# A change to a kernel

A Trainium2 kernel in raw Bass. Each change is traced through the code before it is run; then its result is given, and at the end why.

## The inputs

The reference program's inputs, by name, type and shape:

~~~text
r_gnn_feature: float32 [2048, 128]
ids: int32 [2048, 33]
tbl_0: float32 [1250, 128]
tbl_1: float32 [1250, 128]
tbl_2: float32 [1250, 128]
tbl_3: float32 [1250, 128]
tbl_4: float32 [12500, 128]
tbl_5: float32 [12500, 128]
tbl_6: float32 [1000, 128]
tbl_7: float32 [125000, 128]
tbl_8: float32 [1250, 128]
tbl_9: float32 [12500, 128]
tbl_10: float32 [12500, 128]
tbl_11: float32 [12500, 128]
tbl_12: float32 [1000, 128]
tbl_13: float32 [1250, 128]
tbl_14: float32 [12500, 128]
tbl_15: float32 [1250, 128]
tbl_16: float32 [1000, 128]
tbl_17: float32 [1000, 128]
tbl_18: float32 [1000, 128]
tbl_19: float32 [1000, 128]
tbl_20: float32 [12500, 128]
tbl_21: float32 [1250, 128]
tbl_22: float32 [12500, 128]
tbl_23: float32 [1000, 128]
tbl_24: float32 [1000, 128]
tbl_25: float32 [1250, 128]
tbl_26: float32 [1250, 128]
tbl_27: float32 [1250, 128]
tbl_28: float32 [1250, 128]
tbl_29: float32 [1000, 128]
tbl_30: float32 [1250, 128]
tbl_31: float32 [1250, 128]
tbl_32: float32 [1000, 128]
W_top1: float32 [384, 512]
b_top1: float32 [512]
W_top2: float32 [512, 256]
b_top2: float32 [256]
W_top3: float32 [256, 1]
L0_rec_attn_W: float32 [128, 128]
L0_rec_attn_b: float32 [128]
~~~

## The kernel

This version passes the check below. Parts that the changes do not touch are left out, as marked.

~~~python
from contextlib import ExitStack
import concourse.bass as bass
from concourse import mybir
F32 = mybir.dt.float32
BF16 = mybir.dt.bfloat16
I32 = mybir.dt.int32
ALU = mybir.AluOpType
ACT = mybir.ActivationFunctionType
AX = mybir.AxisListType
P = 128
B, F, D = 2048, 33, 128
TILE = P
TILES = B // TILE
Q = 4
QCOLS = P // Q
STEPS = QCOLS
# ... lines 17 to 23 stand in the diff
FM = F - 1
PAIRS = F * SHIFTS
HALF = PAIRS // 2
STEP_COLS = Q * PAIRS
BANK = 512
UNITS = P // Q
PAIRED = 2
HALVES = 2
WAVES = PAIRED * HALVES
HIGH_STEPS = 3 * R // 2
ROWS = P // 2
PER_ROWS = Q // 2
SLOTS = 2 * PAIRED
SUM_BEHIND = 2
RING = 3
# ... lines 39 to 52 stand in the diff
    order = []
    for blk in range(BLOCKS):
        order += [(1, blk, c) for c in range(L1)]
# ... lines 56 to 59 left out
TOWER = tower_order()
MIXES_AFTER = {(1, 0, 3): 1, (2, 0, 0): 1,
               (2, 1, 0): 2, (2, 1, 1): 2, (1, 2, 3): 1, (3, 1, 0): 1, (2, 2, 0): 2}
assert sum(MIXES_AFTER.values()) == MIX_BEHIND
def late_mixes(n):
    first = ALL_CHUNKS - MIX_BEHIND + sum(MIXES_AFTER.get(bank, 0) for bank in TOWER[:n])
# ... lines 66 to 69 left out
def high_slot(k, j):
    return R // 2 * k + j if j < R // 2 else R // 2 + j
def positive(engine, semaphore, count):
# ... lines 73 to 90 stand in the diff
        def psum(name, shape, dt=F32):
            return ctx.enter_context(nc.psum_tensor(name, shape, dt))
        def sem(name):
            return ctx.enter_context(nc.semaphore(name))
# ... lines 95 to 115 stand in the diff
        low = sb("low", [P, SLOTS, PAIRS])
        high = sb("high", [P, HIGH_STEPS, PAIRED, PAIRS])
        sign_col = [sb(f"sign_col{i}", [P, R, PAIRED, QCOLS]) for i in range(2)]
# ... lines 119 to 124 left out
        folded = sb("folded", [P, FM, FM])
        w_rows = sb("w_rows", [P, 2, R * CHUNKS, ROWS])
        mixed = [sb(f"mixed{i}", [P, Q, R, FM]) for i in range(2)]
# ... lines 128 to 175 stand in the diff
        hidden_ready = sem("hidden_ready")
# ... lines 177 to 183 stand in the diff
        exp_ready = sem("exp_ready")
        fold_step = sem("fold_step")
        folded_ready = sem("folded_ready")
        w_stored = sem("w_stored")
        w_loaded = sem("w_loaded")
        mix_ready = sem("mix_ready")
        mix_copied = sem("mix_copied")
        mix_scaled = sem("mix_scaled")
# ... lines 192 to 196 left out
        def by_row(banks, first):
            return banks[:, first:first + 2, :].rearrange("p h (a x) -> p (h a) x", a=PER_ROWS)[:, :, 0:R * FM]
        def by_pair(banks, bank, r):
            return banks[:, bank, :].rearrange("p (a x) -> p a x", a=PER_ROWS)[:, :, FM * r:FM * (r + 1)]
        def late_home(u):
# ... lines 202 to 310 stand in the diff
                             y_rows[UNITS * q:UNITS * q + 1].rearrange("one (k b) -> one k b", b=P)
                             ).then_inc(y_stored, 16)
# ... lines 313 to 346 stand in the diff
                    at = bass.ds(PAIRED * s + pair, 1)
                    if half == 0:
                        act.wait_ge(sum_ready, PAIRED * s + pair + 1)
# ... lines 350 to 353 left out
                    act.wait_ge(raw_ready, WAVES * (s + R) + w + 1)
                    into = high[:, high_slot(k, j), pair] if half else low[:, PAIRED * (j % 2) + pair]
                    act.activation(
                        into.rearrange("p (c n) -> p c n", c=2), raw[:, at_ring:at_ring + 2, 0:HALF], ACT.Relu,
                        bias=g_shift[:, at] if half else bias[:, HALVES * pair:HALVES * pair + 1],
                        scale=g_size[:, at] if half else 1.0).then_inc(hidden_ready, 1)
            def copy_mix(u, k):
                act.wait_ge(ao_ready, u + 1)
                act.wait_ge(mix_ready, u + 3)
                act.activation(mixed[k][:].rearrange("p q r f -> p q (r f)"), by_row(raw, 2 * MIX_SLOT), ACT.Copy
                               ).then_inc(mix_copied, 1)
            def exp(t):
                positive(act, folded_ready, t)
                act.wait_ge(max_ready, t + 1)
                act.activation(skew_write[:, 1:SHIFTS + 1, :].rearrange("p (h s) i -> p h s i", h=2),
                               scores[:, :, 0:HALF].rearrange("p h (s i) -> p h s i", i=F), ACT.Exp,
                               bias=neg_max[:, 0:1], accum_out=row_sum[:, 0:1]).then_inc(exp_ready, 1)
# ... lines 371 to 418 stand in the diff
            exp(TILES - 1)
            for n, (layer, blk, c) in enumerate(TOWER):
                bank = raw[:, n % 4, :]
                if layer == 1:
                    act.wait_ge(l1_summed, L1 * blk + c + 1)
                    act.activation(h1[:, c, :], h1[:, c, :], ACT.Relu).then_inc(tower_taken, 1)
                elif layer == 2:
                    act.wait_ge(tower_ready, n + 1)
                    act.activation(h2[:, c, :], bank, ACT.Relu, bias=b2_sb[:, c:c + 1]).then_inc(tower_taken, 1)
# ... lines 428 to 432 left out
        def _(dve):
            dve.sem_inc(ao_ready, 2)
            dve.sem_inc(sum_ready, SLOTS)
            dve.memset(onehot[:], 0.0).then_inc(onehot_made, 1)
# ... lines 437 to 453 stand in the diff
            dve.wait_ge(g_step, 1)
            dve.tensor_scalar(sign, sign, -1.0, None, ALU.add).then_inc(g_step, 1)
            dve.wait_ge(g_step, 2)
            dve.tensor_tensor(size, of_high, sign, ALU.mult).then_inc(g_step, 1)
            dve.tensor_tensor(to_low, of_low, sign, ALU.mult).then_inc(g_step, 1)
            dve.wait_ge(g_step, 3)
# ... lines 460 to 472 stand in the diff
                at, step_q = row.offset, FX
                left = bass.AP(row.tensor, at, [row.ap[0], [step_q, Q], [0, SHIFTS], [1, F]])
                right = bass.AP(row.tensor, at + 1, [row.ap[0], [step_q, Q], [1, SHIFTS], [1, F]])
# ... lines 476 to 485 left out
            def add_halves(s, k, j):
                for pair in range(PAIRED):
                    upper = high[:, high_slot(k, j), pair]
                    dve.wait_ge(hidden_ready, RING + WAVES * s + HALVES * (pair + 1))
# ... lines 490 to 527 left out
            def two_chunks(t, parity, c, mixes, softmax=False):
                for k in range(2):
                    n = CHUNKS * t + c + k
                    dve.wait_ge(kept, n + 1)
                    for j in range(R):
                        m = R * (c + k) + j
                        multiply(STEPS * t + m, m, parity, j)
                        if j == 0:
                            place_signs(n, c + k, k)
                        if softmax and k == 1 and j == 0:
                            find_max(t - 1)
                        if type(t) is not int or t > 0 or type(c) is not int or m >= SUM_BEHIND:
                            add_halves(STEPS * t + m - SUM_BEHIND, k if j >= SUM_BEHIND else 1 - k, (j - SUM_BEHIND) % R)
                        if softmax and k == 1 and j == 1:
                            fold(t - 1)
                        if mixes and j == 3:
                            if type(c) is int and c == 0:
# ... lines 545 to 557 stand in the diff
                add_halves(s, 1, s % R)
# ... lines 559 to 565 stand in the diff
                                      ALU.add).then_inc(l1_summed, 1)
                if n == L1 - 1:
                    fold(TILES - 1)
                for u in late_mixes(n):
                    finish_mix(u, u // CHUNKS, u // CHUNKS % 2, u % CHUNKS, u % 2, bank=late_home(u))
        @block.tensor
        def _(pe):
# ... lines 573 to 595 stand in the diff
                            rows, dims = slice(ROWS * h, ROWS * (h + 1)), slice(d, d + D // 2)
                            last = pe.matmul(by_pair(bank[0], bank[1] + h, r)[dims], x_mix[k][rows, r, dims],
                                             w_rows[rows, parity, CHUNKS * r + c, :], start=True, stop=True)
                last.then_inc(mix_ready, 1)
            def hide(s, j, after_mix=None, after_turn=None):
                pe.wait_ge(products_ready, s + 1)
                for w in range(WAVES):
                    at_ring = 2 * wave_slot(j, w)
                    if j == GUESTS_AT and w == 0:
                        evicted(s - 1, WAVES - 1)
                    elif j == GUESTS_AT and w == 1:
                        if after_mix is not None:
                            pe.wait_ge(mix_copied, after_mix + 1)
                    elif j == GUESTS_AT and w == 2:
                        if after_turn is not None:
                            pe.wait_ge(kept, after_turn + 1)
                    else:
                        pe.wait_ge(hidden_ready, WAVES * s + w + 1)
                    for c in range(2):
                        for q in range(Q):
                            at = q * PAIRS + c * HALF
                            last = pe.matmul(raw[UNITS * q:UNITS * (q + 1), at_ring + c, 0:HALF],
                                             attn_wt[:, UNITS * w:UNITS * (w + 1)],
                                             products[j][:, at:at + HALF], start=True, stop=True)
                    last.then_inc(raw_ready, 1)
            def score(n, k, first=False):
                pe.wait_ge(sign_ready, n + 1)
                pe.wait_ge(sum_ready, SLOTS + PAIRED * R * (n + 1))
                for h in range(2):
                    for pair in range(PAIRED):
                        for j in range(R):
                            last = pe.matmul(scores[QCOLS * j:QCOLS * (j + 1), h, 0:HALF], sign_col[k][:, j, pair],
# ... lines 628 to 702 stand in the diff
                positive(pe, tower_taken, n - 3)
                if layer == 1:
                    if c == 0:
                        pe.wait_ge(ao_ready, 2 + (blk + 1) * ALL_CHUNKS // BLOCKS)
                    last = pe.matmul(bank, w1_mid[:, c * P:(c + 1) * P], ao[:, cols], start=True, stop=True)
                elif layer == 2:
                    pe.wait_ge(tower_taken, TOWER.index((1, blk, L1 - 1)) + 1)
                    for j in range(L1):
                        last = pe.matmul(bank, w2_sb[:, j, c * P:(c + 1) * P], h1[:, j, :],
                                         start=(j == 0), stop=(j == L1 - 1))
                else:
                    pe.wait_ge(w3_spread, 1)
                    pe.wait_ge(tower_taken, TOWER.index((2, blk, L2 - 1)) + 1)
                    for j in range(L2):
                        for q in range(Q):
                            last = pe.matmul(bank[UNITS * q:UNITS * (q + 1), 0:P], w3_wide[:, j, :],
                                             h2[:, j, P * q:P * (q + 1)], start=(j == 0), stop=(j == L2 - 1))
                last.then_inc(tower_ready, 1)
                for u in late_mixes(n):
# ... lines 722 to 742 stand in the diff
~~~

## The check

Each version is built for the chip and then run in the instruction-level simulator with its race detector on. The run must end, and the outputs must be finite and agree with the reference within bounds. A version can fail by a data race, a semaphore race, a deadlock, NaN or inf, wrong values, a read of memory that it has not written, or a refusal by the build. The simulator fills memory that was never written with NaN and refuses most reads of bytes that still belong to an earlier tile.

## Change 1, to the kernel above

~~~diff
--- before.py
+++ after.py
@@ -17,7 +17,8 @@
 R = 4
 CHUNKS = STEPS // R
 ALL_CHUNKS = TILES * CHUNKS
-TURN_AHEAD = CHUNKS // 2
+TURN_AHEAD = 2
+TURNS_HELD = 4
 MIX_BEHIND = CHUNKS + 2
 SHIFTS = (F - 1) // 2
 FX = F + SHIFTS
@@ -39,14 +40,16 @@
 GUESTS_AT = R // 2
 MIX_SLOT = GUESTS_AT * WAVES % RING
 TURN_SLOT = (GUESTS_AT * WAVES + 1) % RING
+SPARE_SLOT = (GUESTS_AT * WAVES + 2) % RING
 assert (R * WAVES + 2) % RING == 0
-PARTS = [(0, 14), (14, 28), (28, 32), (32, 33)]
 H1, H2 = 512, 256
 BLOCK = 512
 BLOCKS = B // BLOCK
 L1, L2 = H1 // P, H2 // P
-FIELD_GROUPS = [(part, f, min(f + Q, hi)) for part, (lo, hi) in enumerate(PARTS) for f in range(lo, hi, Q)]
-WEIGHTS = 10
+LAST_ROWS = TILE // 2
+LAST_COL = R * FM
+IDS = ALL_CHUNKS * R
+SHARES_FIRST = 10
 assert 2 * HALF == PAIRS and HALF <= BANK and WAVES * UNITS == P
 assert R * FM == P and Q * P == BANK
 def tower_order():
@@ -73,18 +76,19 @@
     if type(count) is not int or count > 0:
         engine.wait_ge(semaphore, count)
 def all_tiles(nc, engine, tile):
-    tile(0, 0, mixes=(False, False), turns=(False, True))
+    tile(0, 0, mixes=(False, False))
     tile(1, 1, mixes=(False, True))
     with nc.Fori(2, TILES - 3, 2, engines=[engine.engine], hint_back_edge=True) as t:
         tile(t, 0)
         tile(t + 1, 1)
     tile(TILES - 2, 0)
-    tile(TILES - 1, 1, turns=(True, False))
-def build(nc, gnn, ids, tables, w1, b1, w2, b2, w3, attn_w, attn_b, y):
-    x_dram = nc.dram_tensor("x_scratch", (TILES, TILE, FM, D), F32, kind="Internal").ap()
-    x_last_dram = nc.dram_tensor("x_last_scratch", (TILES, TILE, D), F32, kind="Internal").ap()
+    tile(TILES - 1, 1, turn_on=False)
+def last_half(v):
+    return v // (CHUNKS // 2) % 2 if v % (CHUNKS // 2) == 0 else None
+def build(nc, ids, table, gnn_t, gnn_spread, attn_wt_in, w1, w2, small, y):
+    x_dram = nc.dram_tensor("x_scratch", (ALL_CHUNKS, P, R, D), F32, kind="Internal").ap()
     w_dram = nc.dram_tensor("weights_scratch", (TILES, TILE, FM, FM), F32, kind="Internal").ap()
-    l1_dram = nc.dram_tensor("layer1_scratch", (P, BLOCKS * L1 * BLOCK), F32, kind="Internal").ap()
+    l1_dram = nc.dram_tensor("layer1_scratch", (P, (BLOCKS - 1) * L1 * BLOCK), F32, kind="Internal").ap()
     with ExitStack() as ctx:
         def sb(name, shape, dt=F32):
             return ctx.enter_context(nc.sbuf_tensor(name, shape, dt))
@@ -95,21 +99,18 @@
         ident = sb("ident", [P, P])
         onehot = sb("onehot", [P, 2 * QCOLS])
         attn_wt = sb("attn_wt", [P, P])
-        bias = sb("bias", [P, WAVES])
+        small_sb = sb("small_sb", [P, WAVES + L1 + 2 * L2])
         w1_mid = sb("w1_mid", [P, H1])
         w2_sb = sb("w2_sb", [P, H1 // P, H2])
-        w3_sb = sb("w3_sb", [P, H2 // P])
         w3_wide = sb("w3_wide", [P, H2 // P, UNITS])
-        b1_sb = sb("b1_sb", [P, H1 // P])
-        b2_sb = sb("b2_sb", [P, H2 // P])
         g_sign = sb("g_sign", [P, B // 2])
         g_low = sb("g_low", [P, B // 2])
         g_size = sb("g_size", [P, B // 2])
         g_shift = sb("g_shift", [P, B // 2])
-        ids_sb = sb("ids_sb", [P, F], I32)
-        x_b = sb("x_b", [P, F, D])
-        x_turn = [sb(f"x_turn{i}", [P, R, D]) for i in range(2)]
-        x_turn_last = [sb(f"x_turn_last{i}", [ROWS, D]) for i in range(2)]
+        ids_sb = sb("ids_sb", [P, IDS + TILES + 2], I32)
+        x_turn = sb("x_turn", [P, TURNS_HELD, R, D])
+        x_last = sb("x_last", [P, D])
+        l1_first = sb("l1_first", [P, L1 * BLOCK])
         x_mix = [sb(f"x_mix{i}", [P, R, D]) for i in range(2)]
         xt = sb("xt", [P, 2, TILE, FX])
         products = [sb(f"products{i}", [P, STEP_COLS]) for i in range(R)]
@@ -128,48 +129,45 @@
         ao = sb("ao", [P, B])
         low_flat = low[:].rearrange("p s n -> p (s n)")
         high_flat = high[:].rearrange("p s j n -> p (s j n)")
-        g_rows = high_flat[:, 0:B].rearrange("p (t a) -> p t a", a=D)
+        bias = small_sb[:, 0:WAVES]
+        b1_sb = small_sb[:, WAVES:WAVES + L1]
+        b2_sb = small_sb[:, WAVES + L1:WAVES + L1 + L2]
+        w3_sb = small_sb[:, WAVES + L1 + L2:WAVES + L1 + 2 * L2]
+        spread = high_flat[:, 0:B].rearrange("p (w s) -> p w s", w=WAVES)
         gt = high_flat[:, B:2 * B]
-        attn_w_rows = high_flat[:, 2 * B:2 * B + D]
-        w1_gnn = high_flat[:, 2 * B + D:2 * B + D + H1]
-        w1_ends = high_flat[:, 2 * B + D + H1:2 * B + D + 3 * H1].rearrange("p (c n) -> p c n", n=H1)
+        w1_gnn = high_flat[:, 2 * B:2 * B + H1]
+        w1_ends = high_flat[:, 2 * B + H1:2 * B + 3 * H1].rearrange("p (c n) -> p c n", n=H1)
         y_rows = low_flat[:, 0:B // Q]
         h1 = products[1][:, 0:L1 * BLOCK].rearrange("p (c n) -> p c n", n=BLOCK)
         h2 = products[0][:, 0:L2 * BLOCK].rearrange("p (c n) -> p c n", n=BLOCK)
-        staged = [xt[:, 1].rearrange("p b f -> p (b f)"), ao[:]]
-        STAGED = 3 * L1 * BLOCK
-        x_b_flat = x_b[:].rearrange("p f d -> p (f d)")
-        l1_gnn = [x_b_flat[:, 0:L1 * BLOCK], x_b_flat[:, L1 * BLOCK:2 * L1 * BLOCK],
+        staged = xt[:, 1].rearrange("p b f -> p (b f)")
+        l1_gnn = [l1_first[:], x_turn[:].rearrange("p k r d -> p (k r d)"),
                   high_flat[:, 0:L1 * BLOCK], high_flat[:, L1 * BLOCK:2 * L1 * BLOCK]]
         raw = psum("raw", [P, 2 * RING, BANK])
         scores = psum("scores", [P, 2, BANK])
         constants = sem("constants")
         skewed_zeroed = sem("skewed_zeroed")
         w_rows_zeroed = sem("w_rows_zeroed")
-        start_in = sem("start_in")
-        weights_in = sem("weights_in")
+        wt_in = sem("wt_in")
+        w1_ends_in = sem("w1_ends_in")
+        gt_in = [sem(f"gt_in{i}") for i in range(BLOCKS)]
+        spread_in = sem("spread_in")
+        small_in = sem("small_in")
+        tower_in = sem("tower_in")
         onehot_made = sem("onehot_made")
-        start_turned = sem("start_turned")
-        start_kept = sem("start_kept")
         w1_added = sem("w1_added")
         w3_spread = sem("w3_spread")
         l1_product = sem("l1_product")
         l1_kept = sem("l1_kept")
         l1_stored = sem("l1_stored")
         l1_loaded = [sem(f"l1_loaded{i}") for i in range(BLOCKS)]
-        fields_turned = sem("fields_turned")
-        fields_kept = sem("fields_kept")
         ids_in = sem("ids_in")
-        part_free = sem("part_free")
-        gathered = [sem(f"gathered{i}") for i in range(len(PARTS))]
-        x_stored = [sem(f"x_stored{i}") for i in range(len(PARTS))]
-        turn_loaded = [sem(f"turn_loaded{i}") for i in range(2)]
+        ids_ready = sem("ids_ready")
+        turn_loaded = [sem(f"turn_loaded{i}") for i in range(TURNS_HELD)]
+        last_loaded = sem("last_loaded")
+        x_stored = [sem(f"x_stored{i}") for i in range(TURNS_HELD)]
         mix_loaded = [sem(f"mix_loaded{i}") for i in range(2)]
-        mix_loads = sem("mix_loads")
         turned = sem("turned")
-        turns_begun = sem("turns_begun")
-        mixes_begun = sem("mixes_begun")
-        last_zeroed = sem("last_zeroed")
         kept = sem("kept")
         products_ready = sem("products_ready")
         raw_ready = sem("raw_ready")
@@ -177,7 +175,6 @@
         sum_ready = sem("sum_ready")
         sign_ready = sem("sign_ready")
         scored = sem("scored")
-        g_spread = sem("g_spread")
         g_step = sem("g_step")
         max_found = sem("max_found")
         max_ready = sem("max_ready")
@@ -202,109 +199,69 @@
             return (scores, 0) if u % 2 else (raw, 4)
         skew_write = skewed[:, 0:F * (FX + 1)].rearrange("p (i w) -> p w i", w=FX + 1)
         skew_read = skewed[:, 0:F * FX].rearrange("p (i w) -> p i w", w=FX)
-        START = 1 + TILES
         G_STEPS = 6
         ONEHOTS = 1 + Q
         block = ctx.enter_context(nc.Block())
         @block.sync
         def _(sp):
-            def next_ids(t):
-                sp.dma_start(ids_sb[:], ids[bass.ds(t * TILE, TILE), :]).then_inc(ids_in, 16)
-            def store_x(t):
-                for part, (lo, hi) in enumerate(PARTS):
-                    sp.wait_ge(gathered[part], 16 * (hi - lo) * (t + 1))
-                    if hi <= FM:
-                        sp.dma_start(x_dram[bass.ds(t, 1), :, lo:hi, :].rearrange("one b f d -> (one b) f d"),
-                                     x_b[:, lo:hi, :]).then_inc(x_stored[part], 16)
-                    else:
-                        sp.dma_start(x_last_dram[bass.ds(t, 1)].rearrange("one b d -> (one b) d"),
-                                     x_b[:, FM, :]).then_inc(x_stored[part], 16)
-            def chunk_rows(t, c):
-                return x_dram[bass.ds(t, 1)].rearrange(
-                    "one (c r q) f d -> (one c) (q f) r d", q=Q, r=R)[bass.ds(c, 1)].rearrange(
-                    "one p r d -> (one p) r d")
-            def load_turn(v, t, c, k):
-                sp.wait_ge(turned, v - 1)
-                sp.dma_start(x_turn[k][:], chunk_rows(t, c)).then_inc(turn_loaded[k], 16)
-                sp.dma_start(x_turn_last[k][0:Q * R], x_last_dram[bass.ds(t, 1)].rearrange(
-                    "one (c b) d -> (one c) b d", b=Q * R)[bass.ds(c, 1)].rearrange("one b d -> (one b) d")
-                    ).then_inc(turn_loaded[k], 16)
-            def load_mix(u, t, c, k):
+            def store_x(v):
+                k = v % TURNS_HELD
+                sp.wait_ge(turn_loaded[k], 16 * R * (v // TURNS_HELD + 1))
+                sp.dma_start(x_dram[v], x_turn[:, k]).then_inc(x_stored[k], 16)
+            def load_mix(u):
                 sp.wait_ge(mix_ready, u + 1)
-                sp.sem_inc(mix_loads, 1)
-                sp.dma_start(x_mix[k][:], chunk_rows(t, c)).then_inc(mix_loaded[k], 16)
+                sp.wait_ge(x_stored[u % TURNS_HELD], 16 * (u // TURNS_HELD + 1))
+                sp.dma_start(x_mix[u % 2][:], x_dram[u]).then_inc(mix_loaded[u % 2], 16)
             def turn_weights(t, parity):
                 sp.wait_ge(folded_ready, t + 1)
                 sp.dma_start(w_dram[bass.ds(t, 1)].rearrange("one b i k -> (one b) (i k)"),
                              folded[:].rearrange("p i k -> p (i k)")).then_inc(w_stored, 16)
                 sp.wait_ge(w_stored, 16 * (t + 1))
-                positive(sp, mix_ready, 2 + CHUNKS * max(t - 1, 0) if type(t) is int else 2 + CHUNKS * (t - 1))
+                sp.wait_ge(mix_ready, 2 + CHUNKS * max(t - 1, 0))
                 for q in range(Q):
                     at = FM * (q % PER_ROWS)
                     sp.dma_start(w_rows[FM * q:FM * (q + 1), parity, :, at:at + FM],
                                  w_dram[bass.ds(t, 1)].rearrange("one (rc q) i k -> q i (one rc) k", q=Q)[q]
                                  ).then_inc(w_loaded, 16)
-            sp.dma_start(ids_sb[:], ids[0:TILE, :]).then_inc(ids_in, 16)
-            sp.dma_start(attn_w_rows, attn_w).then_inc(start_in, 16)
-            sp.dma_start(g_rows, gnn.rearrange("(t p) a -> p t a", p=P)).then_inc(start_in, 16)
-            with nc.allow_non_contiguous_dma(reason="a column of 32 biases for each quarter of the units"):
-                for q in range(Q):
-                    sp.dma_start(bias[UNITS * q:UNITS * (q + 1)], attn_b.rearrange("(w u) -> u w", u=UNITS)
-                                 ).then_inc(weights_in, 16)
-            sp.dma_start(w1_ends, w1.rearrange("(c p) n -> p c n", p=P)[:, 0:3:2]).then_inc(weights_in, 16)
-            sp.dma_start(w1_mid[:], w1[P:2 * P]).then_inc(weights_in, 16)
-            sp.dma_start(w2_sb[:], w2.rearrange("(c p) n -> p c n", p=P)).then_inc(weights_in, 16)
-            with nc.allow_non_contiguous_dma(reason="biases and w3, one column per 128 values"):
-                sp.dma_start(w3_sb[:], w3.rearrange("(c p) one -> p (c one)", p=P)).then_inc(weights_in, 16)
-                sp.dma_start(b1_sb[:], b1.rearrange("(c p) -> p c", p=P)).then_inc(weights_in, 16)
-                sp.dma_start(b2_sb[:], b2.rearrange("(c p) -> p c", p=P)).then_inc(weights_in, 16)
-            store_x(0)
-            next_ids(1)
-            sp.wait_ge(last_zeroed, 2)
+            sp.dma_start(ids_sb[:], ids).then_inc(ids_in, 16)
+            sp.dma_start(w1_ends, w1.rearrange("(c p) n -> p c n", p=P)[:, 0:3:2]).then_inc(w1_ends_in, 16)
+            sp.dma_start(gt[:, 0:BLOCK], gnn_t[:, 0:BLOCK]).then_inc(gt_in[0], 16)
+            sp.dma_start(small_sb[:], small).then_inc(small_in, 16)
+            sp.dma_start(attn_wt[:], attn_wt_in).then_inc(wt_in, 16)
+            sp.dma_start(gt[:, BLOCK:2 * BLOCK], gnn_t[:, BLOCK:2 * BLOCK]).then_inc(gt_in[1], 16)
+            sp.dma_start(spread, gnn_spread).then_inc(spread_in, 16)
+            for blk in range(2, BLOCKS):
+                cols = slice(BLOCK * blk, BLOCK * (blk + 1))
+                sp.dma_start(gt[:, cols], gnn_t[:, cols]).then_inc(gt_in[blk], 16)
+            for v in range(TURNS_HELD):
+                store_x(v)
+            sp.dma_start(w1_mid[:], w1[P:2 * P]).then_inc(tower_in, 16)
+            sp.dma_start(w2_sb[:], w2.rearrange("(c p) n -> p c n", p=P)).then_inc(tower_in, 16)
             sp.wait_ge(l1_kept, BLOCKS * L1)
-            sp.dma_start(l1_dram[:, 0:STAGED], staged[0][:, 0:STAGED]).then_inc(l1_stored, 16)
-            sp.dma_start(l1_dram[:, STAGED:], staged[1]).then_inc(l1_stored, 16)
+            sp.dma_start(l1_dram, staged[:, 0:(BLOCKS - 1) * L1 * BLOCK]).then_inc(l1_stored, 16)
             def load_l1(blk):
-                sp.dma_start(l1_gnn[blk], l1_dram[:, L1 * BLOCK * blk:L1 * BLOCK * (blk + 1)]
+                sp.dma_start(l1_gnn[blk], l1_dram[:, L1 * BLOCK * (blk - 1):L1 * BLOCK * blk]
                              ).then_inc(l1_loaded[blk], 16)
-            def tile(t, parity, mixes=(True, True), turns=(True, True)):
-                if turns[1]:
-                    store_x(t + 1)
-                    if type(t) is not int or t + 2 < TILES:
-                        next_ids(t + 2)
-                else:
-                    for part in range(len(PARTS)):
-                        sp.wait_ge(x_stored[part], 16 * TILES)
-                    load_l1(0)
-                    load_l1(1)
-                for k in range(2):
-                    n = CHUNKS * t + k
-                    if turns[0]:
-                        load_turn(n + TURN_AHEAD + 2, t, k + TURN_AHEAD + 2, k)
-                    if mixes[1]:
-                        load_mix(n + 2 - MIX_BEHIND, t - 1, k, k)
-                if type(t) is int and t == 1:
+            for n in range(ALL_CHUNKS):
+                t, c = n // CHUNKS, n % CHUNKS
+                if n + TURNS_HELD < ALL_CHUNKS:
+                    store_x(n + TURNS_HELD)
+                if t > 0:
+                    load_mix(n - CHUNKS)
+                if n == CHUNKS + 1:
                     sp.wait_ge(w_rows_zeroed, 1)
-                    sp.wait_ge(l1_stored, 2 * 16)
-                if type(t) is not int or t > 0:
-                    turn_weights(t - 1, 1 - parity)
-                if turns[1] or mixes[1]:
-                    with sp.Fori(2, CHUNKS - 1, 2) as c:
-                        if turns[1]:
-                            for part in range(len(PARTS)):
-                                sp.wait_ge(x_stored[part], 16 * (t + 2))
-                        for k in range(2):
-                            n = CHUNKS * t + c + k
-                            if turns[1]:
-                                load_turn(n + TURN_AHEAD + 2, t + 1, c + k + 2 + TURN_AHEAD - CHUNKS, k)
-                            if mixes[1]:
-                                load_mix(n + 2 - MIX_BEHIND, t - 1, c + k, k)
-            all_tiles(nc, sp, tile)
+                if t > 0 and c == 1:
+                    turn_weights(t - 1, (t - 1) % 2)
+            sp.wait_ge(l1_stored, 16)
+            sp.wait_ge(turned, ALL_CHUNKS)
+            for k in range(TURNS_HELD):
+                sp.wait_ge(x_stored[k], 16 * ALL_CHUNKS // TURNS_HELD)
+            load_l1(1)
             turn_weights(TILES - 1, 1)
             for blk in range(2, BLOCKS):
                 load_l1(blk)
-            for c in range(CHUNKS):
-                load_mix(CHUNKS * (TILES - 1) + c, TILES - 1, c, c % 2)
+            for u in range(ALL_CHUNKS - CHUNKS, ALL_CHUNKS):
+                load_mix(u)
             sp.wait_ge(tower_taken, len(TOWER))
             for q in range(Q):
                 sp.dma_start(y.rearrange("(k q b) one -> q k (b one)", q=Q, b=P)[q:q + 1],
@@ -313,34 +270,37 @@
             sp.wait_ge(y_stored, 16 * Q)
         @block.gpsimd
         def _(pool):
-            def gather(f, part):
-                pool.indirect_dma_start(x_b[:, f, :], None, tables[f],
-                                        bass.IndirectOffsetOnAxis(ap=ids_sb[:, f:f + 1], axis=0)
-                                        ).then_inc(gathered[part], 16)
+            def gather(out, at):
+                return pool.indirect_dma_start(out, None, table,
+                                               bass.IndirectOffsetOnAxis(ap=ids_sb[:, at:at + 1], axis=0))
+            def gather_chunk(v):
+                k = v % TURNS_HELD
+                if v >= TURNS_HELD:
+                    pool.wait_ge(turned, v - TURNS_HELD + 1)
+                    pool.wait_ge(x_stored[k], 16 * (v // TURNS_HELD))
+                for r in range(R):
+                    gather(x_turn[:, k, r, :], R * v + r).then_inc(turn_loaded[k], 16)
+            def gather_last(t):
+                positive(pool, turned, CHUNKS * t - CHUNKS // 2 + 1)
+                gather(x_last[:], IDS + t).then_inc(last_loaded, 16)
             pool.memset(ident[:], 0.0).then_inc(constants, 1)
             pool.wait_ge(constants, 1)
             pool.affine_select(out=ident[:], in_=ident[:], compare_op=ALU.not_equal, fill=1.0, base=0,
                                pattern=[[-1, P]], channel_multiplier=1).then_inc(constants, 1)
-            pool.wait_ge(ids_in, 16)
-            for part, (lo, hi) in enumerate(PARTS):
-                for f in range(lo, hi):
-                    gather(f, part)
+            pool.wait_ge(ids_ready, 2)
+            gather_chunk(0)
+            gather_last(0)
+            gather_chunk(1)
             pool.memset(skewed[:], 0.0).then_inc(skewed_zeroed, 1)
-            for k in range(2):
-                pool.memset(x_turn_last[k][:], 0.0).then_inc(last_zeroed, 1)
             pool.memset(w_rows[:], 0.0).then_inc(w_rows_zeroed, 1)
-            pool.wait_ge(fields_turned, len(FIELD_GROUPS))
-            with pool.Fori(1, TILES) as t:
-                for part, (lo, hi) in enumerate(PARTS):
-                    pool.wait_ge(x_stored[part], 16 * t)
-                    pool.wait_ge(ids_in, 16 * (t + 1))
-                    pool.sem_inc(part_free, 1)
-                    for f in range(lo, hi):
-                        gather(f, part)
+            pool.wait_ge(ids_ready, 3)
+            for v in range(2, ALL_CHUNKS):
+                if v % CHUNKS == 0:
+                    gather_last(v // CHUNKS)
+                gather_chunk(v)
         @block.scalar
         def _(act):
             act.sem_inc(hidden_ready, RING)
-            act.sem_inc(kept, CHUNKS)
             def relu(s, n, k, j):
                 for w in range(WAVES):
                     pair, half, at_ring = w // HALVES, w % HALVES, 2 * wave_slot(j, w)
@@ -371,48 +331,49 @@
             def chunk_of_xt(parity, c):
                 return xt[:, parity].rearrange("p (c r q) f -> p c q r f", q=Q, r=R)[:, bass.ds(c, 1)].rearrange(
                     "p one q r f -> p (one q) r f")
-            def keep_turned(v, parity, c, again):
+            def keep_turned(v, parity, c, half, again, slot=TURN_SLOT):
                 if again:
                     positive(act, mix_scaled, v - 2 * CHUNKS + 1)
                 act.wait_ge(turned, v + 1)
                 at = chunk_of_xt(parity, c)
-                fields = by_row(raw, 2 * TURN_SLOT).rearrange("p q (r f) -> p q r f", f=FM)
-                last = raw[:, 2 * TURN_SLOT, R * FM:R * FM + Q * R]
+                fields = by_row(raw, 2 * slot).rearrange("p q (r f) -> p q r f", f=FM)
+                if half is not None:
+                    positive(act, mix_scaled, v - 2 * CHUNKS + CHUNKS // 2)
+                    act.activation(xt[:, parity, LAST_ROWS * half:LAST_ROWS * (half + 1), FM],
+                                   raw[:, 2 * slot + half, LAST_COL:LAST_COL + LAST_ROWS], ACT.Copy)
                 act.activation(at[:, :, :, F:FX], fields[:, :, :, 0:SHIFTS], ACT.Copy)
-                act.activation(at[:, :, :, FM], last.rearrange("p (r q) -> p q r", q=Q), ACT.Copy)
                 act.activation(at[:, :, :, 0:FM], fields, ACT.Copy).then_inc(kept, 1)
-            def two_chunks(t, parity, c, half, mixes, turns, softmax=False):
+            def two_chunks(t, parity, c, mixes, turns, softmax=False):
                 for k in range(2):
                     n = CHUNKS * t + c + k
-                    to = (n + TURN_AHEAD, (parity, 1 - parity)[half], c + k + (TURN_AHEAD, TURN_AHEAD - CHUNKS)[half])
                     for j in range(R):
                         if j == GUESTS_AT:
                             if mixes:
                                 copy_mix(n - MIX_BEHIND, k)
                             if turns:
-                                keep_turned(*to, again=mixes)
+                                ahead = c + k + TURN_AHEAD
+                                keep_turned(n + TURN_AHEAD, parity if ahead < CHUNKS else 1 - parity, ahead % CHUNKS,
+                                            last_half(ahead), again=type(t) is not int or t > 1 or ahead >= CHUNKS)
                         if softmax and k == 1 and j == 0:
                             exp(t - 1)
                         relu(R * n + j, n, k, j)
-            def tile(t, parity, mixes=(True, True), turns=(True, True)):
-                two_chunks(t, parity, 0, 0, mixes[0], turns[0], softmax=type(t) is not int or t > 0)
-                two_chunks(t, parity, 2, 0, mixes[1], turns[0])
+            def tile(t, parity, mixes=(True, True), turn_on=True):
+                two_chunks(t, parity, 0, mixes[0], True, softmax=type(t) is not int or t > 0)
+                for c in range(2, CHUNKS - 2, 2):
+                    two_chunks(t, parity, c, mixes[1], True)
                 if type(t) is int and t == 0:
-                    act.wait_ge(l1_stored, 2 * 16)
-                with act.Fori(TURN_AHEAD, CHUNKS - 1, 2) as c:
-                    two_chunks(t, parity, c, 1, mixes[1], turns[1])
-            act.wait_ge(weights_in, 16 * WEIGHTS)
+                    act.wait_ge(l1_stored, 16)
+                two_chunks(t, parity, CHUNKS - 2, mixes[1], turn_on)
+            act.wait_ge(small_in, 16)
             act.activation(row_sum[:], bias[:, 0:1], ACT.Exp)
-            for g, (part, lo, hi) in enumerate(FIELD_GROUPS):
-                act.wait_ge(fields_turned, g + 1)
-                fields = raw[:, g % 4, 0:TILE * (hi - lo)].rearrange("p (f b) -> p f b", b=TILE)
-                again = max(min(hi, SHIFTS) - lo, 0)
-                if again:
-                    act.activation(xt[:, 0].rearrange("p b f -> p f b")[:, F + lo:F + lo + again],
-                                   fields[:, 0:again], ACT.Copy)
-                act.activation(xt[:, 0].rearrange("p b f -> p f b")[:, lo:hi], fields, ACT.Copy
-                               ).then_inc(fields_kept, 1)
-            act.wait_ge(start_kept, START)
+            for n in range(BLOCKS * L1):
+                if n == SHARES_FIRST:
+                    keep_turned(0, 0, 0, 0, False)
+                act.wait_ge(l1_product, n + 1)
+                home, at = (l1_first, n) if n < L1 else (staged, n - L1)
+                act.activation(home[:, BLOCK * at:BLOCK * (at + 1)], raw[:, 4 + n % 2, 0:BLOCK], ACT.Identity,
+                               bias=b1_sb[:, n % L1:n % L1 + 1]).then_inc(l1_kept, 1)
+            keep_turned(1, 0, 1, None, False, slot=SPARE_SLOT)
             act.wait_ge(g_step, G_STEPS)
             act.wait_ge(skewed_zeroed, 1)
             all_tiles(nc, act, tile)
@@ -437,17 +398,23 @@
             dve.wait_ge(onehot_made, 1)
             for q in range(Q):
                 dve.memset(onehot[UNITS * q:UNITS * (q + 1), QCOLS + q:QCOLS + q + 1], 1.0).then_inc(onehot_made, 1)
-            for n in range(START):
-                dve.wait_ge(start_turned, n + 1)
-                dst = attn_wt[:] if n == 0 else gt[:, (n - 1) * TILE:n * TILE]
-                dve.tensor_copy(dst, raw[:, 4 + n % 2, 0:TILE]).then_inc(start_kept, 1)
-            dve.wait_ge(weights_in, 16 * WEIGHTS)
+            dve.wait_ge(ids_in, 16)
+            first, last = R * 2, ids_sb[:, IDS:IDS + TILES]
+            of_fields, of_last = [ids_sb[:, IDS + TILES + i:IDS + TILES + i + 1] for i in range(2)]
+            def row_numbers(at, offset):
+                return dve.tensor_tensor(at, at, bass.AP(offset.tensor, offset.offset, [offset.ap[0], [0, at.shape[1]]]),
+                                         ALU.add)
+            row_numbers(ids_sb[:, 0:first], of_fields).then_inc(ids_ready, 1)
+            row_numbers(last, of_last).then_inc(ids_ready, 1)
+            row_numbers(ids_sb[:, first:IDS], of_fields).then_inc(ids_ready, 1)
+            dve.wait_ge(w1_ends_in, 16)
             dve.tensor_tensor(w1_gnn, w1_ends[:, 0], w1_ends[:, 1], ALU.add).then_inc(w1_added, 1)
+            dve.wait_ge(small_in, 16)
             dve.wait_ge(onehot_made, ONEHOTS)
-            dve.tensor_copy(w3_wide[:], bass.AP(w3_sb[:].tensor, w3_sb[:].offset,
-                                                [w3_sb[:].ap[0], [1, H2 // P], [0, UNITS]])).then_inc(w3_spread, 1)
-            dve.wait_ge(g_spread, WAVES)
-            of_low, of_high = [raw[:, half:WAVES:HALVES, :] for half in range(HALVES)]
+            dve.tensor_copy(w3_wide[:], bass.AP(w3_sb.tensor, w3_sb.offset,
+                                                [w3_sb.ap[0], [1, H2 // P], [0, UNITS]])).then_inc(w3_spread, 1)
+            dve.wait_ge(spread_in, 16)
+            of_low, of_high = [spread[:, half:WAVES:HALVES, :] for half in range(HALVES)]
             as_pairs = [g[:].rearrange("p (s j) -> p j s", j=PAIRED) for g in (g_sign, g_low, g_size, g_shift)]
             sign, to_low, size, shift = as_pairs
             dve.tensor_scalar(sign, of_high, 0.0, 2.0, ALU.is_ge, ALU.mult).then_inc(g_step, 1)
@@ -460,13 +427,6 @@
             for pair in range(PAIRED):
                 w = HALVES * pair + 1
                 dve.tensor_scalar(shift[:, pair], size[:, pair], bias[:, w:w + 1], None, ALU.mult).then_inc(g_step, 1)
-            for n in range(BLOCKS * L1):
-                dve.wait_ge(l1_product, n + 1)
-                at = n * BLOCK % STAGED
-                dve.tensor_scalar(staged[n * BLOCK // STAGED][:, at:at + BLOCK], raw[:, 4 + n % 2, 0:BLOCK],
-                                  b1_sb[:, n % L1:n % L1 + 1], None, ALU.add).then_inc(l1_kept, 1)
-            dve.wait_ge(start_kept, START)
-            dve.wait_ge(fields_kept, len(FIELD_GROUPS))
             def multiply(s, m, tile_parity, parity):
                 dve.wait_ge(raw_ready, WAVES * (s + 1))
                 row = xt[:, tile_parity, bass.ds(Q * m, 1), 0:F]
@@ -545,13 +505,11 @@
                                 finish_mix(n - MIX_BEHIND, t - 2, parity, c + k + CHUNKS - 2, k)
                             else:
                                 finish_mix(n - MIX_BEHIND, t - 1, 1 - parity, c + k - 2, k)
-            def tile(t, parity, mixes=(True, True), turns=(True, True)):
-                if type(t) is int and t == 1:
-                    dve.wait_ge(l1_stored, 2 * 16)
+            def tile(t, parity, mixes=(True, True), turn_on=True):
                 later = type(t) is not int or t > 0
                 two_chunks(t, parity, 0, mixes[0], softmax=later)
                 two_chunks(t, parity, 2, mixes[1])
-                with dve.Fori(TURN_AHEAD, CHUNKS - 1, 2) as c:
+                with dve.Fori(4, CHUNKS - 1, 2) as c:
                     two_chunks(t, parity, c, mixes[1])
             all_tiles(nc, dve, tile)
             for s in range(STEPS * TILES - SUM_BEHIND, STEPS * TILES):
@@ -559,7 +517,9 @@
             find_max(TILES - 1)
             for n, (layer, blk, c) in enumerate(TOWER):
                 if layer == 1:
-                    if c == 0:
+                    if c == 0 and blk == 0:
+                        dve.wait_ge(l1_kept, L1)
+                    elif c == 0:
                         dve.wait_ge(l1_loaded[blk], 16)
                     dve.wait_ge(tower_ready, n + 1)
                     dve.tensor_tensor(h1[:, c, :], raw[:, n % 4, :], l1_gnn[blk][:, BLOCK * c:BLOCK * (c + 1)],
@@ -573,23 +533,26 @@
             pe.sem_inc(raw_ready, R * WAVES)
             pe.sem_inc(mix_ready, 2)
             pe.sem_inc(scored, 2)
-            pe.sem_inc(turned, CHUNKS)
             def evicted(s, w):
                 pe.wait_ge(hidden_ready, RING + WAVES * s + w + 1)
-            def turn(n, v, pairs, k):
-                pe.wait_ge(turn_loaded[k], 32 * (pairs + 1))
-                evicted(R * n + GUESTS_AT - 1, WAVES - 2)
-                pe.sem_inc(turns_begun, 1)
+            def turn(v, slot=TURN_SLOT):
+                k = v % TURNS_HELD
+                pe.wait_ge(turn_loaded[k], 16 * R * (v // TURNS_HELD + 1))
                 for r in range(R):
                     for h in range(2):
                         rows = slice(ROWS * h, ROWS * (h + 1))
-                        pe.transpose(by_pair(raw, 2 * TURN_SLOT + h, r), x_turn[k][rows, r, :], ident[rows, rows])
-                pe.transpose(raw[:, 2 * TURN_SLOT, R * FM:R * FM + ROWS], x_turn_last[k][:], ident[0:ROWS, 0:ROWS]
-                             ).then_inc(turned, 1)
-            def mix(u, pairs, t, parity, c, k, bank):
+                        last = pe.transpose(by_pair(raw, 2 * slot + h, r), x_turn[rows, k, r, :], ident[rows, rows])
+                half = last_half(v)
+                if half is not None:
+                    pe.wait_ge(last_loaded, 16 * (v // CHUNKS + 1))
+                    rows = slice(LAST_ROWS * half, LAST_ROWS * (half + 1))
+                    last = pe.transpose(raw[:, 2 * slot + half, LAST_COL:LAST_COL + LAST_ROWS], x_last[rows, :],
+                                        ident[rows, rows])
+                last.then_inc(turned, 1)
+            def mix(u, bank):
+                t, parity, c, k = u // CHUNKS, u // CHUNKS % 2, u % CHUNKS, u % 2
                 pe.wait_ge(w_loaded, 16 * R * (t + 1))
-                pe.wait_ge(mix_loaded[k], 16 * (pairs + 1))
-                pe.sem_inc(mixes_begun, 1)
+                pe.wait_ge(mix_loaded[k], 16 * (u // 2 + 1))
                 for r in range(R):
                     for d in range(0, D, D // 2):
                         for h in range(2):
@@ -628,75 +591,46 @@
                                              high[:, high_slot(k, j), pair, h * HALF:(h + 1) * HALF],
                                              start=first and pair == 0, stop=False, skip_group_check=True)
                 last.then_inc(scored, 1)
-            def two_chunks(t, parity, c, pairs, mixes, turns, head=False):
-                for k in range(2):
-                    n = CHUNKS * t + c + k
-                    u = n - MIX_BEHIND if mixes else None
-                    v = n + TURN_AHEAD if turns else None
-                    hide(R * n, 0)
-                    hide(R * n + 1, 1)
-                    if mixes:
-                        evicted(R * n + GUESTS_AT - 1, WAVES - RING)
-                        if head:
-                            mix(u, pairs - MIX_BEHIND // 2, t - 2, parity, c + k + CHUNKS - 2, k, (raw, 2 * MIX_SLOT))
-                        else:
-                            mix(u, pairs - MIX_BEHIND // 2, t - 1, 1 - parity, c + k - 2, k, (raw, 2 * MIX_SLOT))
-                    if turns:
-                        turn(n, v, pairs + (TURN_AHEAD - CHUNKS) // 2, k)
-                    if head and k == 1:
-                        positive(pe, exp_ready, t)
-                    if not (head and k == 0 and type(t) is int and t == 0):
-                        score(n - 1, 1 - k, first=head and k == 1)
-                    hide(R * n + 2, 2, after_mix=u, after_turn=v)
-                    hide(R * n + 3, 3)
-            def tile(t, parity, mixes=(True, True), turns=(True, True)):
-                pairs = CHUNKS // 2 * t
-                two_chunks(t, parity, 0, pairs, mixes[0], turns[0], head=True)
-                two_chunks(t, parity, 2, pairs + 1, mixes[1], turns[0])
-                for pair in range(TURN_AHEAD // 2, CHUNKS // 2):
-                    two_chunks(t, parity, 2 * pair, pairs + pair, mixes[1], turns[1])
-            pe.wait_ge(constants, 2)
-            pe.wait_ge(start_in, 2 * 16)
-            for n in range(START):
-                if n >= 2:
-                    pe.wait_ge(start_kept, n - 1)
-                pe.transpose(raw[:, 4 + n % 2, 0:TILE],
-                             attn_w_rows if n == 0 else g_rows[:, n - 1, :], ident[:]).then_inc(start_turned, 1)
-            pe.wait_ge(start_kept, START)
-            for w in range(WAVES):
-                for q in range(Q):
-                    last = pe.matmul(raw[UNITS * q:UNITS * (q + 1), w, :], ident[:, UNITS * w:UNITS * (w + 1)],
-                                     gt.rearrange("p (s q) -> p q s", q=Q)[:, q], start=True, stop=True)
-                last.then_inc(g_spread, 1)
-            pe.wait_ge(w1_added, 1)
+            def chunk(n):
+                k = n % 2
+                u = n - MIX_BEHIND if n >= MIX_BEHIND else None
+                v = n + TURN_AHEAD if n + TURN_AHEAD < ALL_CHUNKS else None
+                hide(R * n, 0)
+                hide(R * n + 1, 1)
+                if u is not None:
+                    evicted(R * n + GUESTS_AT - 1, WAVES - RING)
+                    mix(u, (raw, 2 * MIX_SLOT))
+                if v is not None:
+                    evicted(R * n + GUESTS_AT - 1, WAVES - 2)
+                    turn(v)
+                if n % CHUNKS == 1:
+                    positive(pe, exp_ready, n // CHUNKS)
+                if n > 0:
+                    score(n - 1, 1 - k, first=n % CHUNKS == 1)
+                hide(R * n + 2, 2, after_mix=u, after_turn=v)
+                hide(R * n + 3, 3)
             def share_of_g(n):
                 blk, c = n // L1, n % L1
+                if c == 0:
+                    pe.wait_ge(gt_in[blk], 16)
                 positive(pe, l1_kept, n - 1)
                 pe.matmul(raw[:, 4 + n % 2, 0:BLOCK], w1_gnn[:, c * P:(c + 1) * P],
                           gt[:, blk * BLOCK:(blk + 1) * BLOCK], start=True, stop=True).then_inc(l1_product, 1)
-            def turn_fields(these):
-                pe.wait_ge(gathered[these], 16 * (PARTS[these][1] - PARTS[these][0]))
-                for g, (part, lo, hi) in enumerate(FIELD_GROUPS):
-                    if part == these:
-                        positive(pe, fields_kept, g - 3)
-                        for f in range(lo, hi):
-                            last = pe.transpose(raw[:, g % 4, TILE * (f - lo):TILE * (f - lo + 1)], x_b[:, f, :],
-                                                ident[:])
-                        last.then_inc(fields_turned, 1)
+            pe.wait_ge(constants, 2)
+            pe.wait_ge(w1_added, 1)
             for n in range(BLOCKS * L1):
-                if n == BLOCKS * L1 // 2:
-                    pe.wait_ge(g_step, G_STEPS)
-                    turn_fields(0)
+                if n == SHARES_FIRST:
+                    turn(0)
                 share_of_g(n)
-            for part in range(1, len(PARTS)):
-                turn_fields(part)
+            turn(1, SPARE_SLOT)
+            pe.wait_ge(wt_in, 16)
             pe.wait_ge(onehot_made, ONEHOTS)
-            tile(0, 0, mixes=(False, False), turns=(False, True))
-            tile(1, 1, mixes=(False, True))
-            for t in range(2, TILES - 1):
-                tile(t, t % 2)
-            tile(TILES - 1, 1, turns=(True, False))
+            pe.wait_ge(l1_kept, BLOCKS * L1)
+            pe.wait_ge(kept, TURN_AHEAD)
+            for n in range(ALL_CHUNKS):
+                chunk(n)
             score(ALL_CHUNKS - 1, 1)
+            pe.wait_ge(tower_in, 2 * 16)
             for n, (layer, blk, c) in enumerate(TOWER):
                 cols = slice(blk * BLOCK, (blk + 1) * BLOCK)
                 bank = raw[:, n % 4, :]
@@ -722,21 +656,37 @@
                     if u % 2:
                         pe.wait_ge(exp_ready, TILES)
                     pe.wait_ge(mix_scaled, u - 1)
-                    mix(u, u // 2, u // CHUNKS, u // CHUNKS % 2, u % CHUNKS, u % 2, late_home(u))
+                    mix(u, late_home(u))
 def kernel(**inputs):
     import numpy as np
     import concourse.bacc as bacc
     from concourse.bass_utils import run_bass_kernel_spmd
     nc = bacc.Bacc("TRN2", target_bir_lowering=False, num_devices=1)
     arrays = {}
-    def given(name):
-        a = np.ascontiguousarray(inputs[name])
+    def laid_out(name, a):
+        a = np.ascontiguousarray(a)
         arrays[f"in_{name}"] = a
         return nc.dram_tensor(f"in_{name}", a.shape, mybir.dt.from_np(a.dtype), kind="ExternalInput").ap()
-    gnn, ids = given("r_gnn_feature"), given("ids")
-    tables = [given(f"tbl_{f}") for f in range(F)]
-    rest = [given(n) for n in ("W_top1", "b_top1", "W_top2", "b_top2", "W_top3", "L0_rec_attn_W", "L0_rec_attn_b")]
+    def columns(a):
+        return np.asarray(a).reshape(-1, P).T
+    tables = [np.asarray(inputs[f"tbl_{f}"]) for f in range(F)]
+    table = laid_out("tables", np.concatenate(tables))
+    first_row = np.cumsum([0] + [len(a) for a in tables[:-1]])
+    of_partition = np.stack([np.tile(first_row[:FM], Q), np.full(P, first_row[FM])], axis=1)
+    ids = np.asarray(inputs["ids"])
+    ids = laid_out("ids", np.concatenate(
+        [ids[:, :FM].reshape(IDS, Q, FM).transpose(1, 2, 0).reshape(P, IDS), ids[:, FM].reshape(TILES, P).T,
+         of_partition.astype(ids.dtype)], axis=1))
+    gnn_t = np.asarray(inputs["r_gnn_feature"]).T
+    gnn_spread = laid_out("gnn_spread", gnn_t.reshape(WAVES, UNITS, B // Q, Q).transpose(3, 1, 0, 2).reshape(
+        P, WAVES, B // Q))
+    gnn_t = laid_out("gnn_t", gnn_t)
+    attn_wt = laid_out("attn_wt", np.asarray(inputs["L0_rec_attn_W"]).T)
+    w1, w2 = laid_out("W_top1", inputs["W_top1"]), laid_out("W_top2", inputs["W_top2"])
+    small = laid_out("small", np.concatenate(
+        [np.tile(np.asarray(inputs["L0_rec_attn_b"]).reshape(WAVES, UNITS).T, (Q, 1)), columns(inputs["b_top1"]),
+         columns(inputs["b_top2"]), columns(inputs["W_top3"])], axis=1))
     y = nc.dram_tensor("out_y", (B, 1), F32, kind="ExternalOutput").ap()
-    build(nc, gnn, ids, tables, *rest, y)
+    build(nc, ids, table, gnn_t, gnn_spread, attn_wt, w1, w2, small, y)
     result = run_bass_kernel_spmd(nc, [arrays], core_ids=[0])
     return result.results[0]["out_y"]
~~~

### Trace

1. The diff, hunk by hunk.
- Constants: TURN_AHEAD goes from 4 to 2. TURNS_HELD=4, SPARE_SLOT, LAST_ROWS=64, LAST_COL=128, IDS=512 and SHARES_FIRST=10 are new.
- all_tiles and scratch: the `turns` flags become `turn_on`. x_dram becomes [128,P,R,D], and l1_dram holds three blocks.
- SBUF: x_b and x_turn_last go. x_turn has four slots. x_last, l1_first, small_sb and a wider ids_sb are new.
- Views and semaphores: spread, gt and w1 regions lie in high_flat. `staged` is xt[:,1] only.
- sync, gpsimd: gathers fill x_turn directly, sp stores to x_dram, and both loops are unrolled.
- scalar: keep_turned takes `half` and a slot, and ACT evicts the shares.
- vector: row numbers are added, and the start eviction is removed.
- tensor: `chunk(n)` replaces two_chunks, and the start is reordered.
- host: one concatenated table and prelaid inputs.

2. Sizes. CHUNKS=8, ALL_CHUNKS=128, PAIRS=528.
- high_flat has 6·2·528=6336 floats, and the w1 views end at 4096+1536=5632.
- xt[:,1] has 128·49=6272 floats, and the shares need 3·2048=6144.
- x_turn flattens to 4·4·128=2048=L1·BLOCK.
- Removed bytes per partition are 16896+1024 and some columns. Added are 8192+4096+1988+512+48. The total falls.

3. Does the host layout match?
- ids: `reshape(IDS, Q, FM).transpose(1, 2, 0)` puts batch 4m+q, field f at partition 32q+f, column m. Chunk v reads columns 4v+r, so the batch is 16v+4r+q. That is chunk_of_xt's "(c r q)".
- Offsets tile first_row[:32] four times. Column IDS+t holds field 32 of batch 128t+p.
- gnn_spread (w,u,s,q)→(q,u,w,s) equals the old ident matmul, raw[32q+u,w,s]=gt[32w+u,4s+q].
- small has 4+4+2+2=12 columns, in the order of the views.
- attn_wt is now transposed on the host, as PE did before.

4. Is the row-number add legal and exact? It is an int32 SBUF tensor_tensor with a zero-step operand. The Trainium skill's Vector page says the arithmetic is fp32, exact below 2^24. The printed tables have 252,500 rows in total, so every row number is below that bound. The third add writes columns 8:512 while gathers 0 and 1 read 0:8 and 512, so the bytes are disjoint. The pool waits `ids_ready` 3 before chunk 2.

5. Can a gather overwrite live x_turn? gather_chunk(4) waits turned≥1 and x_stored[0]≥16. gather_chunk(127), k=3, waits turned≥124 and x_stored[3]≥16·31=496. Both readers, PE's transpose and sp's store, are finished. PE's own wait is 64·(v//4+1), the sum of all four gathers. The next round cannot start until both waiters of turn_loaded have passed, so no partial count can satisfy it.

6. x_last. gather_last(1) waits turned≥8-4+1=5, so turn(4), the half=1 reader, has finished. turn(8) waits last_loaded≥32. The last one, t=15, waits turned≥117, which follows turn(116). This holds.

7. PSUM in `turn`. Fields use columns 0..127 and 256..383 of each bank, and the last field uses 128..191. Could two row tiles write one bank? half=0 reads rows 0:64 into bank 2·slot, as h=0 does. half=1 reads rows 64:128 into bank 2·slot+1, as h=1 does. One bank gets one row tile, so the page's row-tile collision does not arise.

8. Banks at the start. Shares use 4 and 5, turn(0) uses 0 and 1. SPARE_SLOT=10%3=1, so turn(1) uses 2 and 3. ACT reads each after `turned` or `l1_product`. Share n waits l1_kept n-1, so its bank is drained. PE waits `l1_kept` 16 and `kept` 2 before chunk 0, which covers the ready credits in hidden_ready.
Queue orders agree: PE runs shares 0..9, turn(0), shares 10..15, turn(1), and ACT follows the same order.

9. Steady ring. wave_slot is left out. The constants place the turn at ring index 9, whose previous user is index 6, step j=1 wave 2. `evicted(R * n + GUESTS_AT - 1, WAVES - 2)` covers that. After it, hide waits kept≥n+3, exactly keep_turned(n+2)'s increment.

10. xt hazards. The half write covers four chunks of column FM, so does it overwrite a row still needed? At v=16 it waits mix_scaled≥16-12=4, meaning mixes 0..3 of that parity are scaled. At v=20 it waits 8. For v=12 the count is 0, and parity 1 is in first use. Could the stronger wait deadlock? At chunk n it needs n-10, given by finish_mix(n-11) on DVE at chunk n-1, j=3, before anything DVE needs from chunk n. finish_mix's body is left out, but the paired counts agree with its numbering.
The FM copy has no increment. The later ACT copy carries `kept`, and the ACT queue is strict FIFO. Chunks v+1..v+3 wait a later `kept` still.

11. xt[:,1] as staging. The first parity-1 write is v=8, at n=6. ACT waits l1_stored≥16 before that `two_chunks(t, parity, CHUNKS - 2, ...)`. sp issues the store after store_x(0..3) and l1_kept 16. gathers 2 and 3 need no `turned`, so there is no cycle. The removed DVE wait guarded ao, which is no longer staged.

12. sp's order: can its serial loop block?
- Iteration n does store_x(n+4), which needs turn(n) at PE chunk n-2, then load_mix(n-8), which needs mix(n-10) at chunk n.
- mix(n-10) itself needs the load of iteration n-2.
- At n=9 sp waits for fold(0) at DVE chunk 9. PE chunk 9 needs turn(11), whose gather needs store_x(7), issued at iteration 3.
- Weights for tile 0 arrive before mix(0) at chunk 10.
- Last: iteration 127 loads u=119 after mix(117). The tail loads 120..127.

13. w_rows reuse. turn_weights(t) waits mix_ready≥2+8(t-1), so all mixes of tile t-2 are done, the previous user of that parity. x_mix[k] is reloaded only after mix(u-2). Its source wait on x_stored[u%4] orders the DRAM read.

14. High region at the start. spread is consumed before G_STEPS, gt and w1_gnn before l1_product 16. ACT meets both before its first relu. sp fills gt, spread and w1_ends under separate semaphores, each waited for by its reader. small_in is awaited by ACT and DVE, tower_in by PE at 32, and wt_in by PE before attn_wt.

15. Tail. `load_l1(1)` overwrites x_turn only after turned 128 and every x_stored at 512. load_l1(2) follows fold(15), as before. Block 0 reads l1_first after l1_kept 4. l1_dram slices (blk-1) match the staged order. DVE's `Fori(4, CHUNKS - 1, 2)` keeps its old trips, 4 and 6. ACT's ints 0, 2, 4 and then 6 give ahead 2..9, with v=128 and 129 suppressed by turn_on=False and PE's `v=None`.

16. Weighing. No fault was followed to failure. The riskiest new access is ACT's 64-row write of xt column FM across four chunks, closed by `positive(act, mix_scaled, v - 2 * CHUNKS + CHUNKS // 2)`. Residual risk is the int32 add and the unseen finish_mix. The forecast is a pass.

Verdict before the run: it passes the check (chance of passing: 84 in 100).

### Result

The version passed the check. It also gave the right result on a Trainium2 chip.

## Why change 1 passed

A near version failed with a data race:

~~~text
PsumBankConflict: PSUM bank conflict (core 0): PE WRITE(raw) and the earlier PE WRITE(raw) both use PSUM bank 0, partitions 0-31, and nothing orders them: the earlier instruction is PE instruction #392 and engine PE is only synchronized with PE instructions through #377. PSUM collision: two Tensor Engine matmuls from different row tiles (stationary operands at SBUF partitions 0 and 64, tiling mode 64x128) write the same PSUM bank quadrant (partitions 0-127 and 0-127) without ordering. The PE array runs different row tiles of one tiling mode concurrently; on trn2 this is NRT error 1004 (PSUM_COLLISION) at 4 or more fp32 columns per matmul and silently wrong sums at 1-2 columns.
[cut]
~~~

From that version to this one:

~~~diff
--- before.py
+++ after.py
@@ -341,5 +341,5 @@
                     positive(act, mix_scaled, v - 2 * CHUNKS + CHUNKS // 2)
                     act.activation(xt[:, parity, LAST_ROWS * half:LAST_ROWS * (half + 1), FM],
-                                   raw[:, 2 * slot, LAST_COL:LAST_COL + LAST_ROWS], ACT.Copy)
+                                   raw[:, 2 * slot + half, LAST_COL:LAST_COL + LAST_ROWS], ACT.Copy)
                 act.activation(at[:, :, :, F:FX], fields[:, :, :, 0:SHIFTS], ACT.Copy)
                 act.activation(at[:, :, :, 0:FM], fields, ACT.Copy).then_inc(kept, 1)
@@ -547,5 +547,5 @@
                     pe.wait_ge(last_loaded, 16 * (v // CHUNKS + 1))
                     rows = slice(LAST_ROWS * half, LAST_ROWS * (half + 1))
-                    last = pe.transpose(raw[:, 2 * slot, LAST_COL:LAST_COL + LAST_ROWS], x_last[rows, :],
+                    last = pe.transpose(raw[:, 2 * slot + half, LAST_COL:LAST_COL + LAST_ROWS], x_last[rows, :],
                                         ident[rows, rows])
                 last.then_inc(turned, 1)
~~~

The easiest place to break is the transpose of the last field in `turn`. `last_half(4)` is 1, so `x_last[64:128]` is the stationary operand of row tile 64. `TURN_SLOT` is 9 % 3 = 0. The `h=0` transposes of that turn put rows 0:64 into bank 0, and the `h=1` ones put rows 64:128 into bank 1.

This version writes `raw[:, 2 * slot + half, ...]`, so the upper half goes to bank 1 with its own row tile. For `half=0` both are in bank 0 from row tile 0. Each bank therefore gets one row tile.

The near version wrote `raw[:, 2 * slot, ...]`. With `half=1`, row tile 64 wrote bank 0 beside row tile 0. The columns, 128..191 against 0..127 and 256..383, are disjoint, which does not help. The message names bank 0 and stationary operands at partitions 0 and 64. The message calls PE #392 the earlier of the two writes, so in `turn(4)` it is likely an `h=0` transpose into bank 0, and the last-field transpose is the later write; the message prints no line.

The deciding rule is in the message and on the PSUM page: different row tiles of one tiling mode may not write one bank quadrant unordered, and PE queue order is not enough. The ACT copy reads the same `2 * slot + half`, so the values still reach column `FM`. The chip run of this version was right; the near version on a chip is not run.

The trace in hindsight. The forecast was right. Step 7 decided it: it asked whether two row tiles could write one bank, and closed it with half=0 in bank 2·slot and half=1 in bank 2·slot+1, exactly the lines that differ. The recounted numbers hold: turned≥117 for x_last, 496 for x_stored[3], 512 in the tail, mix_scaled n-10. Step 16 ranked the xt column write as riskiest, while the near version broke at the access of step 7.

Step 9 rested on the left-out `wave_slot`, and steps 10 and 12 partly on the left-out `finish_mix` and `fold`. The simulator and chip results settle the doubt about the int32 row-number add for these tables only.

To carry over. When a transpose or matmul is changed to take its stationary operand from another partition half, check that every PSUM bank quadrant it shares with unordered TensorE writes of the same tiling mode comes from the same row tile, even if the columns are disjoint.
